# A change to a kernel

A Trainium2 kernel in raw Bass. Each change is traced through the code before it is run; then its result is given, and at the end why.

## The inputs

From the reference program:

~~~python
kernel_name = 'mk_gnn_resnorm_d2_gnn_r8_7746ac'
_drawn_inputs = setup_inputs
def setup_inputs(seed: int=0):
    np.random.seed(seed)
    _w = jnp.asarray
    def _rec_inputs():
        import jax
        import jax.numpy as jnp
        _gk = jax.random.key(seed)
        x = -0.0002117 + 1 * jax.random.normal(jax.random.fold_in(_gk, 1), (12500, 256), jnp.float32)
        src = jax.random.randint(jax.random.fold_in(_gk, 2), (200000,), 0, 12500, jnp.int32)
        dst = jax.random.randint(jax.random.fold_in(_gk, 3), (200000,), 0, 12500, jnp.int32)
        _o = jnp.argsort(dst, stable=True)
        src = src[_o]
        dst = dst[_o]
        return (x, src, dst)
    x, src, dst = _rec_inputs()
    def _L0_gnn_setup():
        import jax, jax.numpy as jnp
        import numpy as np
        N, D_DIM, K, R = (12500, 256, 4, 16)
        E_RAND = 200000
        ETA, LAM, C = (0.5, 0.1, 0.5)
        key = jax.random.key(seed)
        k1, k2, k3, k4 = jax.random.split(key, 4)
        Z = jax.random.normal(k1, (N, D_DIM), jnp.float32)
        U = jax.random.normal(k2, (K, D_DIM, R), jnp.float32) / np.float32(np.sqrt(D_DIM))
        Dmat = jax.random.normal(k3, (D_DIM, D_DIM), jnp.float32) / np.float32(np.sqrt(D_DIM))
        head_w = jnp.ones((K,), jnp.float32) / K
        rnd = jax.random.randint(k4, (2, E_RAND), 0, N)
        loops = jnp.stack([jnp.arange(N), jnp.arange(N)])
        edge_index = jnp.concatenate([rnd, loops], axis=1)
        return {'Z': Z, 'U': U, 'Dmat': Dmat, 'head_w': head_w, 'edge_index': edge_index}
    _L0_gnn_all = _L0_gnn_setup()
    _L0_gnn_in = {k: v for k, v in _L0_gnn_all.items() if k in ('U', 'Dmat', 'head_w')}
    del _L0_gnn_all
    def _L1_gnn_setup():
        import jax, jax.numpy as jnp
        import numpy as np
        N, IN_CH, HEADS, OUT_CH, E = (6250, 256, 4, 64, 100000)
        key = jax.random.key(seed)
        k1, k2, k3, k4, k5 = jax.random.split(key, 5)
        x = jax.random.normal(k1, (N, IN_CH), dtype=jnp.float32)
        edge_index = jax.random.randint(k2, (2, E), 0, N, dtype=jnp.int64)
        bw = float(np.sqrt(6.0 / (IN_CH + HEADS * OUT_CH)))
        ba = float(np.sqrt(6.0 / (HEADS + OUT_CH)))
        weight = jax.random.uniform(k3, (IN_CH, HEADS * OUT_CH), jnp.float32, -bw, bw)
        attn_l = jax.random.uniform(k4, (HEADS, OUT_CH), jnp.float32, -ba, ba)
        attn_r = jax.random.uniform(k5, (HEADS, OUT_CH), jnp.float32, -ba, ba)
        return {'x': x, 'edge_index': edge_index, 'weight': weight, 'attn_l': attn_l, 'attn_r': attn_r}
    _L1_gnn_all = _L1_gnn_setup()
    _L1_gnn_in = {k: v for k, v in _L1_gnn_all.items() if k in ('weight', 'attn_l', 'attn_r')}
    del _L1_gnn_all
    return {'x': x, 'src': src, 'dst': dst, 'L0_gnn_U': _L0_gnn_in['U'], 'L0_gnn_Dmat': _L0_gnn_in['Dmat'], 'L0_gnn_head_w': _L0_gnn_in['head_w'], 'L1_gnn_weight': _L1_gnn_in['weight'], 'L1_gnn_attn_l': _L1_gnn_in['attn_l'], 'L1_gnn_attn_r': _L1_gnn_in['attn_r']}
def setup_inputs(seed=0):
    import zlib
    import numpy as np
    out = dict(_drawn_inputs(seed))
    spreads = {'L0_gnn_head_w': (0.25, 0.6)}
    factors = {'L0_gnn_U': 2.913}
    for name, (base, spread) in spreads.items():
        noise = np.random.default_rng([zlib.crc32(name.encode()), seed]).standard_normal(out[name].shape)
        drawn = base * np.exp(spread * noise) if base else spread * noise
        out[name] = jnp.asarray(drawn.astype(out[name].dtype))
    for name, factor in factors.items():
        out[name] = (out[name] * factor).astype(out[name].dtype)
    return out
~~~

## The kernel

This version passes the check below. Parts that the changes do not touch are left out, as marked.

~~~python
from contextlib import ExitStack
import numpy as np
import concourse.bass as bass
from concourse import mybir
from concourse.alu_op_type import AluOpType as ALU
F32 = mybir.dt.float32
I32 = mybir.dt.int32
BF16 = mybir.dt.bfloat16
ACT = mybir.ActivationFunctionType
AX_X = mybir.AxisListType.X
P = 128
N = 12500
E = 200000
D = 256
DC = D // P
K, R = 4, 16
KR = K * R
H, O = 4, 64
HO = H * O
NT = -(-N // P)
ET = -(-E // P)
LASTN = N - (NT - 1) * P
B = 32
S = -(-(ET + NT) // P) * P
SG = S // P
NB = S // B
REAL = ET + NT - 1
G = 8
NG = B // G
Q = 4
NSPARE = 4
ZP = 3
AW = KR + K
XW = HO + H
WW = XW + H
NEG = -1e30
PAD = P * (NT + 2)
ETA, LAM, EPS = 0.5, 0.1, 1e-5
T7 = 7
NG7 = NT // T7
HALVES = ((0, 4), (4, T7))
YT = 2
NY = NT // YT
ADDED_BY_PE = (0, 2, 4, 6)
YB = 4
GB = 4
WARM = 64
XB = 6
L1_GROUPS = tuple((n, n + 7) for n in range(0, NT - 14, 7)) + ((NT - 14, NT - 10), (NT - 10, NT - 6), (NT - 6, NT - 3), (NT - 3, NT))
NL1 = len(L1_GROUPS)
SCAN_PARTS = tuple((c, min(c + 6, AW)) for c in range(0, AW, 6))
assert NT % YT == 0 and NY == NB - 3 and G == 2 * Q
assert NG7 // 2 == 7 and NT % (2 * T7) == 0 and S % (2 * B) == 0 and ET + NT <= S and E % P in (0, 64)
def spread(ap, axis, n):
    shape = list(ap.shape)
    shape[axis] = n
    return ap.broadcast_to(shape)
class Count:
    def __init__(self):
        self.base, self.n, self.i, self.per = 0, 0, None, 0
    def loop(self, i, per):
        self.base, self.n, self.i, self.per = self.base + self.n, 0, i, per
    def end(self, trips):
        assert self.n == self.per, (self.n, self.per)
        self.base, self.n, self.i, self.per = self.base + self.per * trips, 0, None, 0
    def next(self):
        self.n += 1
        return self.base + self.n + (self.i * self.per if self.i is not None else 0)
def program(nc, x, xT, src_rows, dst_rows, u, dmat, head_w, weight, attn_l, attn_r, out):
    ctx = ExitStack()
    with ctx:
        def sb(name, shape, dt=F32):
            return ctx.enter_context(nc.sbuf_tensor(name, shape, dt))
        def sem(name):
            return ctx.enter_context(nc.semaphore(name))
        reset_rows = nc.dram_tensor("reset_rows", (S, P), F32).ap()
        z_table = nc.dram_tensor("z_table", (NT * P, KR), F32).ap()
        xmz_table = nc.dram_tensor("xmz_table", (NT * P, D), F32).ap()
        x1_table = nc.dram_tensor("x1_table", (NT * P, D), F32).ap()
        arena = sb("arena", [P, NT * D])
        at = [0]
        def part(width):
            a = arena[:, at[0]:at[0] + width]
            at[0] += width
            assert at[0] <= NT * D
            return a
        z3 = part((NT + 1) * ZP * KR // 2).bitcast(BF16).rearrange("p (t s c) -> p t s c", s=ZP, c=KR)
        zs = part(2 * B * AW).rearrange("p (h j c) -> p h j c", h=2, j=B)
        dslot = part(S)
# ... lines 90 to 110 left out
        gT = acc[:, :, :].rearrange("p t c -> p (t c)")[:, 0:GB * 512].rearrange("p (r d) -> p r d", r=GB)
        zf = acc[:, :, :].rearrange("p t c -> p (t c)")[:, 0:NT * KR].rearrange("p (t c) -> p t c", c=KR)
        xto = sb("xto", [P, 2, T7, WW])
        xto_flat = xto[:, :, :, :].rearrange("p h t c -> p (h t c)")
# ... lines 115 to 138 left out
        below_b = sb("below_b", [P, P], BF16)
        ones_b = sb("ones_b", [P, P], BF16)
        istep = sb("istep", [P, SG])
        istep_i = sb("istep_i", [P, SG], I32)
# ... lines 143 to 166 left out
        def xpart(width):
            a = xin_flat[:, xat[0]:xat[0] + width]
            xat[0] += width
            assert xat[0] <= 2 * T7 * D
            return a
        prod = xpart(G * KR).rearrange("p (j c) -> p j c", j=G)
        fwd0, fwd, rev0, rev, xexp, eexp = [xpart(P) for _ in range(6)]
        xTb_flat = xTb[:, :, :, :].rearrange("p h t d -> p (h t d)")
# ... lines 175 to 189 left out
        mz = sb("mz", [P, DC, D])
        w3 = sb("w3", [KR, D])
        wtmp = gs
        agn = sb("agn", [P, 2, T7, KR])
        xq = [a.rearrange("p t d -> p (t d)").rearrange("p (c n) -> p c n", c=DC) for a in (xin[:, 0], xin[:, 1], xTb[:, 0], xTb[:, 1])]
        xmz = agn[:, :, :, :].rearrange("p h t c -> p (h t c)")[:, 0:YT * D]
        rec = agn[:, :, :, :].rearrange("p h t c -> p (h t c)")[:, 0:NT * K].rearrange("p (t k) -> p t k", k=K)
        lastcol = sb("lastcol", [P, SG + 1])
        aT = [sslot[0:KR, 0:T7 * P].bitcast(F32), tspace[0:KR, 0:T7 * P].bitcast(F32)]
        stats = sb("stats", [P, T7, 6])
        spare_col = sb("spare_col", [P, 2 * NL1 + 1])
# ... lines 201 to 206 left out
        psum = [ctx.enter_context(nc.psum_tensor(f"bank{i}", [P, 512], F32)) for i in range(8)]
# ... lines 208 to 225 left out
        tab_ps, tab_read = sem("tab_ps"), sem("tab_read")
# ... lines 227 to 260 left out
        FULL = E // P
        HALF = E - FULL * P
        G12 = (SG - 1) * P
        def rows_of(table, t, n):
            return table[bass.ds(t * P, n * P), :].rearrange("(t p) c -> p t c", p=P)
        def summed_by_dve(n):
            return sum(t % T7 not in ADDED_BY_PE for t in range(n + 1))
        def by_pool(u):
            return u % NSPARE == NSPARE - 1
# ... lines 270 to 275 left out
            def load_xT(g):
                sp.dma_start(xq[g % 4], xT[:, :, g * T7 * P:(g + 1) * T7 * P].rearrange("c p n -> p c n")).then_inc(x_in[g % 4], 16)
# ... lines 278 to 294 left out
            def load_resets(b, h):
                sp.dma_start(resets[:, h, 0:P], spread(reset_rows[bass.ds(b * B, B), :].rearrange("j (a e) -> j a e", a=1), 1, K)
                             ).then_inc(resets_in[h], 16)
            for b in range(2):
                load_resets(b, b)
            def load_tiles(n, h):
                sp.dma_start(xe[:, h, :, :], xT[:, :, bass.ds(n * YT * P, YT * P)].rearrange("c p n -> p c n")).then_inc(xe_in[h], 16)
            def turn(b, h, store, load):
                sp.wait_ge(x_ready, b - 1)
                load_resets(b, h)
                if store:
                    sp.wait_ge(xmz_copied, b - 1)
                    sp.dma_start(rows_of(xmz_table, (b - 2) * YT, YT), xmz.rearrange("p (t d) -> p t d", t=YT)).then_inc(xmz_out, 16)
                if load:
                    load_tiles(b - 1, 1 - h)
# ... lines 310 to 316 left out
            def load_rows(g):
                if g == NG7 - 1:
                    sp.dma_start(x1[:, g * T7:NT - 1, :], rows_of(x, g * T7, T7 - 1)).then_inc(x2_in[g], 16)
                    sp.dma_start(x1[0:LASTN, NT - 1, :], x[N - LASTN:N, :]).then_inc(x2_in[g], 16)
                else:
                    sp.dma_start(x1[:, g * T7:(g + 1) * T7, :], rows_of(x, g * T7, T7)).then_inc(x2_in[g], 16)
            def load_xmz(g):
                sp.dma_start(xmz_buf[g % XB], rows_of(xmz_table, g * T7, T7)).then_inc(xmz_in[g % XB], 16)
# ... lines 325 to 360 left out
        def _(pool):
# ... lines 362 to 372 left out
            def gather_block(h, free, steps=B):
                for g in range(NG):
                    if free is not None:
                        pool.wait_ge(parts_ready, free + g + 1)
                        nc.gpsimd.nop(nofuse=True)
                    for j in range(g * G, min((g + 1) * G, steps)):
                        pool.indirect_dma_start(zs[:, h, j, 0:KR], None, z_table,
                                                bass.IndirectOffsetOnAxis(ap=sidx[:, h, j:j + 1], axis=0)).then_inc(gathered[h][g], 16)
            for b in range(2):
# ... lines 382 to 418 left out
            for g in range(NG7):
                pool.wait_ge(rec_ready, 1 if g < 2 else 2)
                a = acc[:, g * T7:(g + 1) * T7, 0:KR].rearrange("p t (k r) -> p t k r", r=R)
                nc.gpsimd.tensor_tensor(a, a, spread(rec[:, g * T7:(g + 1) * T7, :].rearrange("p t (k a) -> p t k a", a=1), 3, R),
                                        ALU.mult).then_inc(agn_ready, 1)
# ... lines 424 to 433 left out
        def _(dve):
            vn = Count()
            PERIOD_STEPS = 3 + 9 + 3
            V = nc.vector
            V.memset(ones_b[:, :], 1.0).then_inc(ones_set, 1)
            V.memset(spare_col[:, 0:1], 1.0)
            V.memset(ones[:, :], 1.0).then_inc(v_step, 1)
# ... lines 441 to 494 left out
            def table_out_of_psum(table, w):
                for g in range(0, SG, 4):
                    m = min(4, SG - g) * P
                    last = V.tensor_copy(table[0:w, g * P:g * P + m], psum[4 + g // 4][0:w, 0:m])
                last.then_inc(tab_read, 1)
            def z_remainder(s, half):
                dve.wait_ge(z_parts, 2 * half + s + 1)
                if s == 0:
                    dve.wait_ge(z_out[half], 16 * T7)
                for t in range(half * NT // 2, (half + 1) * NT // 2, T7):
                    part = slice(t, t + T7)
                    to = zf[:, part, :] if s == 0 else z3[:, part, ZP - 1, :]
                    last = V.tensor_tensor(to, zf[:, part, :], z3[:, part, s, :], ALU.subtract)
                last.then_inc(z_rest, 1)
# ... lines 509 to 603 left out
            dve.wait_ge(prep_ps, 3)
            V.tensor_copy(w3[:, :], psum[4][0:KR, 0:D]).then_inc(prep_read, 1)
            dve.wait_ge(tab_read, 8)
            dve.wait_ge(resets_out, 16)
# ... lines 608 to 613 left out
            def copy_indices(b, h):
                V.tensor_copy(didx[:, h, :], dslot[:, bass.ds(b * B, B)]).then_inc(v_step, 1)
                dve.wait_ge(v_step, vn.next())
            def make_onehot(b, h, g, reused):
                if reused and g == 0:
                    dve.wait_ge(sums_ps, (b - 1) * (B // Q))
                for j in range(g * G, (g + 1) * G):
                    last = V.tensor_scalar(onehot[:, h, j, :], iota_b[:, :], didx[:, h, j:j + 1], None, ALU.is_equal)
                last.then_inc(onehot_ready, 1)
            def head_products(b, h, g, uses):
                dve.wait_ge(zd_ready, NG * b + g + 1)
                here = G if not (type(b) is int and b == NB - 1) else min(G, REAL - b * B - g * G)
                dve.wait_ge(gathered[h][g], 16 * (G * (uses - 1) + here))
                V.tensor_tensor(prod[:, :, :], zs[:, h, g * G:(g + 1) * G, 0:KR],
                                zd_ps[g % 2][:, :].rearrange("p (j c) -> p j c", j=G), ALU.mult).then_inc(zd_used, 1)
                dve.wait_ge(zd_used, NG * b + g + 1)
# ... lines 630 to 636 left out
            def copy_next_indices(b, h):
                V.tensor_copy(sidx[:, h, :], sslot[:, bass.ds(b * B, B)]).then_inc(idx_ready, 1)
            def by_head(row, k):
                return row.rearrange("a (j k) -> a j k", k=K)[:, :, k]
            def begin_scan(b):
                dve.wait_ge(keep_ready, b + 1)
                for c0, c1, r in ((0, KR, R), (KR, AW, 1)):
                    k1 = keepf[:, c0:c1, 1].rearrange("p (k r) -> p k r", r=r)
                    f = fac[:, :].rearrange("p (k a) -> p k a", a=1)
                    scaled = V.scalar_tensor_tensor(k1, spread(f, 2, r) if r > 1 else f, 1.0, k1, ALU.add, ALU.mult)
                scaled.then_inc(v_step, 1)
                dve.wait_ge(v_step, vn.next())
                dve.wait_ge(sums_copied, (b + 1) * (B // Q))
            def scan_parts(to, parts):
                for c0, c1 in parts:
                    part_done = V.tensor_tensor_scan(to[:, c0:c1, :].rearrange("p c j -> p (c j)"), keepf[:, c0:c1, :].rearrange("p c j -> p (c j)"),
                                                     sums[:, c0:c1, :].rearrange("p c j -> p (c j)"), 0.0, ALU.mult, ALU.add)
                return part_done
            def end_scan(b, frm):
                dve.wait_ge(scan_done, b + 1)
                V.tensor_copy(sums[:, :, 0], frm[:, :, B]).then_inc(v_step, 1)
                dve.wait_ge(v_step, vn.next())
            def scan_steps(b, first):
                begin_scan(b)
                if not first:
                    dve.wait_ge(state_stored, B * b)
                scan_parts(state, SCAN_PARTS).then_inc(scan_done, 1)
                end_scan(b, state)
            def period(b, h, uses, reused=True, more_idx=True, more=True):
# ... lines 666 to 668 left out
                def next_onehot(g):
                    if more:
                        make_onehot(b + 1, 1 - h, g, reused)
                        return
                    if g == 0:
                        begin_scan(b - 1)
                    n = len(SCAN_PARTS) // NG
                    part_done = scan_parts(state_a, SCAN_PARTS[g * n:(g + 1) * n])
                    if g == NG - 1:
                        part_done.then_inc(scan_done, 1)
                        end_scan(b - 1, state_a)
                for g in range(NG):
                    head_products(b, h, g, uses)
                if more_idx:
                    copy_next_indices(b + 2, h)
                dve.wait_ge(resets_in[h], 16 * uses)
                V.tensor_reduce(inmin[:, :], rs[:, 1:P], AX_X, ALU.min)
                dve.wait_ge(lt_ready, b + 1)
                V.tensor_tensor_scan(fwd0, rs[:, 0:P], mid_ps[:, 0:P], NEG, ALU.add, ALU.max).then_inc(ends_ready, 1)
                if more:
                    copy_indices(b + 1, 1 - h)
                next_onehot(0)
                dve.wait_ge(ends_row, b + 1)
                V.tensor_copy(rows[0:1, :, :].rearrange("a n q -> a (n q)"), row_ps[0:1, 0:3 * P])
                V.tensor_copy(carry[0:1, 0:K], carry[0:1, P:P + K]).then_inc(v_step, 1)
                dve.wait_ge(v_step, vn.next())
                V.tensor_tensor(rmin[0:1, :], rows[0:1, 1, :], rows[0:1, 2, :], ALU.min)
                V.tensor_tensor(rnext[0:1, 0:P - K], rows[0:1, 1, 0:P - K], rows[0:1, 2, K:P], ALU.add).then_inc(v_step, 1)
                dve.wait_ge(v_step, vn.next())
                for k in range(K):
                    last = V.tensor_tensor_scan(by_head(carry[0:1, K:P + K], k), by_head(rmin[0:1, :], k), by_head(rows[0:1, 0, :], k),
                                                carry[0:1, k:k + 1], ALU.add, ALU.max)
                last.then_inc(carry_ready, 1)
                next_onehot(1)
                dve.wait_ge(carry_col, b + 1)
                V.tensor_copy(ccol[:, :], row_ps[:, 384:385]).then_inc(v_step, 1)
                dve.wait_ge(v_step, vn.next())
                V.tensor_tensor_scan(fwd, rs[:, 0:P], mid_ps[:, 0:P], ccol[:, :], ALU.add, ALU.max).then_inc(v_step, 1)
                dve.wait_ge(v_step, vn.next())
                V.tensor_tensor_scan(rev0[:, ::-1], rs_rev, fwd[:, ::-1], NEG, ALU.add, ALU.max).then_inc(heads_ready, 1)
                next_onehot(2)
                dve.wait_ge(heads_row, b + 1)
                for k in range(K):
                    last = V.tensor_tensor_scan(by_head(back[0:1, :], k)[:, ::-1], by_head(rnext[0:1, :], k)[:, ::-1],
                                                by_head(row_ps[0:1, 0:P], k)[:, ::-1], NEG, ALU.add, ALU.max)
                last.then_inc(v_step, 1)
                dve.wait_ge(v_step, vn.next())
                V.tensor_tensor(backx[0:1, 0:P - K], back[0:1, K:P], rows[0:1, 2, K:P], ALU.add).then_inc(back_ready, 1)
                V.tensor_tensor(ratio[0:1, 0, :], carry[0:1, 0:K], rows[0:1, 2, 0:K], ALU.add).then_inc(v_step, 1)
                next_onehot(3)
                dve.wait_ge(v_step, vn.next())
                V.tensor_tensor(ratio[0:1, 0, :], ratio[0:1, 0, :], back[0:1, 0:K], ALU.subtract)
                dve.wait_ge(back_col, b + 1)
                V.tensor_copy(dcol[:, :], row_ps[:, 385:386]).then_inc(v_step, 1)
                dve.wait_ge(v_step, vn.next())
                V.tensor_tensor_scan(rev[:, ::-1], rs_rev, fwd[:, ::-1], dcol[:, :], ALU.add, ALU.max).then_inc(v_step, 1)
                dve.wait_ge(v_step, vn.next())
                V.tensor_tensor(xexp, mid_ps[:, 0:P], rev, ALU.subtract).then_inc(x_ready, 1)
                if not first and more:
                    scan_steps(b - 1, type(b) is int and b == 1)
                dve.wait_ge(et_ready, b + 1)
                V.tensor_copy(zs[:, h, :, KR:AW], mid_ps[:, 0:P].rearrange("p (j k) -> p j k", k=K)).then_inc(weights_read, 1)
                dve.wait_ge(weights_read, b + 1)
                for g in range(NG):
                    z = zs[:, h, g * G:(g + 1) * G, 0:KR].rearrange("p j (k r) -> p j k r", r=R)
                    w = spread(mid_ps[:, g * G * K:(g + 1) * G * K].rearrange("p (j k a) -> p j k a", k=K, a=1), 3, R)
                    V.tensor_tensor(z, z, w, ALU.mult).then_inc(weighted, 1)
                dve.wait_ge(scale_ready, b + 1)
                V.tensor_scalar(fac[:, :], row_ps[:, 386:386 + K], 1.0, first_col[:, h:h + 1], ALU.subtract, ALU.mult).then_inc(v_step, 1)
                dve.wait_ge(v_step, vn.next())
                for s, rounded, left in ((0, hi_ready, rest_ready), (1, mid_ready, parts_ready)):
                    for g in range(NG):
                        js = slice(g * G, (g + 1) * G)
                        dve.wait_ge(rounded, NG * b + g + 1)
                        V.tensor_tensor(zs[:, h, js, :] if s == 0 else wparts[:, js, ZP - 1, :], zs[:, h, js, :], wparts[:, js, s, :],
                                        ALU.subtract).then_inc(left, 1)
            copy_indices(0, 0)
            for g in range(NG):
                make_onehot(0, 0, g, False)
            period(0, 0, 1, reused=False)
            period(1, 1, 1)
            with nc.vector.Fori(1, NB // 2 - 1) as i:
                vn.loop(i - 1, 2 * PERIOD_STEPS)
                for h in range(2):
                    period(2 * i + h, h, i + 1)
                vn.end(NB // 2 - 2)
            period(NB - 2, 0, NB // 2, more_idx=False)
            period(NB - 1, 1, NB // 2, more_idx=False, more=False)
            begin_scan(NB - 1)
            dve.wait_ge(state_stored, B * (NB - 2))
            scan_parts(state, SCAN_PARTS).then_inc(scan_done, 1)
            dve.wait_ge(last_stored[0], B - B // NSPARE)
            dve.wait_ge(last_stored[1], B // NSPARE)
            dve.wait_ge(xmz_out, 16 * NY)
            for t0, t1 in ((0, 2 * T7), (2 * T7, NT)):
                V.tensor_scalar(rec[:, t0:t1, :], acc[:, t0:t1, KR:AW], 1e-16, None, ALU.add).then_inc(v_step, 1)
                dve.wait_ge(v_step, vn.next())
                V.reciprocal(rec[:, t0:t1, :], rec[:, t0:t1, :]).then_inc(rec_ready, 1)
            def inverse_variance(h, m, ready):
                V.tensor_scalar(rstd[:, h, 0:m, 2], mv[:, h, 0:m, 1], EPS, None, ALU.add).then_inc(v_step, 1)
                dve.wait_ge(v_step, vn.next())
                V.reciprocal(rstd[:, h, 0:m, 2], rstd[:, h, 0:m, 2]).then_inc(ready, 1)
            def norm_bias(h, m, g, rooted, ready):
                dve.wait_ge(rooted, g + 1)
                V.scalar_tensor_tensor(rstd[:, h, 0:m, 1], mv[:, h, 0:m, 0], -1.0, rstd[:, h, 0:m, 0], ALU.mult, ALU.mult).then_inc(ready, 1)
            def row(n):
                return x1[:, n, :]
            def add_rows(n):
                g, t = n // T7, n % T7
                summed = psum[2 + n % YB][:, 0:D] if t in ADDED_BY_PE else xmz_buf[g % XB][:, t, :]
                return V.scalar_tensor_tensor(row(n), summed, 0.0, row(n), ALU.max, ALU.add)
            added = 0
            for k in range(NT + 6):
                if k < NT:
                    g, t = k // T7, k % T7
                    if t == 0:
                        dve.wait_ge(x2_in[g], 16 if g < NG7 - 1 else 32)
                        dve.wait_ge(xmz_in[g % XB], 16 * (g // XB + 1))
                    dve.wait_ge(y_ps, k + 1)
                    if t not in ADDED_BY_PE:
                        b = xmz_buf[g % XB][:, t, :]
                        V.tensor_tensor(b, psum[2 + k % YB][:, 0:D], b, ALU.add).then_inc(y_summed, 1)
                if 1 <= k <= NT:
                    n = k - 1
                    if n % T7 not in ADDED_BY_PE:
                        dve.wait_ge(y_summed, summed_by_dve(n))
                        add_rows(n).then_inc(y_added, 1)
                if k < NT and t in ADDED_BY_PE:
                    add_rows(k).then_inc(y_added, 1)
                if 2 <= k <= NT + 1:
                    n = k - 2
                    dve.wait_ge(y_added, n + 1)
                    V.nop(nofuse=True)
                    V.bn_stats(stats[:, n % T7, :], row(n)).then_inc(stats_ready, 1)
                if 3 <= k <= NT + 2:
                    n = k - 3
                    dve.wait_ge(stats_ready, n + 1)
                    V.nop(nofuse=True)
                    last = V.bn_aggr(mv[:, n // T7 % 2, n % T7, :], stats[:, n % T7, :])
                    if n % T7 == T7 - 1:
                        g = n // T7
                        last.then_inc(v_step, 1)
                        dve.wait_ge(v_step, vn.next())
                        if g >= 2:
                            dve.wait_ge(x1_ready, (g - 1) * T7)
                        inverse_variance(g % 2, T7, var_ready)
                if k >= T7 + 4 and (k - 4) % T7 == 0:
                    g = (k - 4) // T7 - 1
                    norm_bias(g % 2, T7, g, rstd_ready, nb_ready)
            def attend_group(g, n0, n1):
                h, m = g % 2, n1 - n0
                z = lg[:, h, 0:m, :]
                rowsg = xto[:, h, 0:m, 0:HO].rearrange("p t (h o) -> p t h o", h=H)
                dve.wait_ge(xt1_copied, n1)
                V.scalar_tensor_tensor(z, xto[:, h, 0:m, HO:XW], 0.01, xto[:, h, 0:m, HO:XW], ALU.mult, ALU.max).then_inc(v_step, 1)
                dve.wait_ge(v_step, vn.next())
                V.tensor_reduce(lmax[:, 0:m, 0:1], z, AX_X, ALU.max).then_inc(v_step, 1)
                dve.wait_ge(v_step, vn.next())
                V.tensor_tensor(z, z, spread(lmax[:, 0:m, 0:1], 2, H), ALU.subtract).then_inc(lg_ready, 1)
                if g >= 1:
                    norm_bias(1 - h, L1_GROUPS[g - 1][1] - L1_GROUPS[g - 1][0], g - 1, rstd2_ready, nb2_ready)
                dve.wait_ge(lg_exp, g + 1)
                V.tensor_reduce(lmax[:, 0:m, 0:1], z, AX_X, ALU.add).then_inc(v_step, 1)
                dve.wait_ge(v_step, vn.next())
                V.reciprocal(lmax[:, 0:m, 1:2], lmax[:, 0:m, 0:1]).then_inc(v_step, 1)
                dve.wait_ge(v_step, vn.next())
                V.tensor_tensor(z, z, spread(lmax[:, 0:m, 1:2], 2, H), ALU.mult).then_inc(v_step, 1)
                dve.wait_ge(v_step, vn.next())
                for t0 in range(0, m, 2):
                    ts = slice(t0, min(t0 + 2, m))
                    last = V.tensor_tensor(rowsg[:, ts], rowsg[:, ts], spread(z[:, ts, :].rearrange("p t (h a) -> p t h a", a=1), 3, O), ALU.mult)
                last.then_inc(v_step, 1)
                dve.wait_ge(v_step, vn.next())
                V.tensor_reduce(tmp[:, 0:m, :], rowsg.rearrange("p t h o -> p t o h"), AX_X, ALU.add).then_inc(xt_used, 1)
                dve.wait_ge(xt_used, g + 1)
                y = x1[:, n0:n1, :].rearrange("p t (h o) -> p t h o", h=H)
                for t0 in range(0, m, 2):
                    ts = slice(t0, min(t0 + 2, m))
                    last = V.tensor_tensor(y[:, ts], y[:, ts], spread(tmp[:, ts, :].rearrange("p t (a o) -> p t a o", a=1), 2, H), ALU.add)
                last.then_inc(v_step, 1)
                dve.wait_ge(v_step, vn.next())
                V.nop(nofuse=True)
                for t in range(m):
                    last = V.bn_stats(stats[:, t, :], row(n0 + t))
                last.then_inc(v_step, 1)
                dve.wait_ge(v_step, vn.next())
                V.nop(nofuse=True)
                for t in range(m):
                    last = V.bn_aggr(mv[:, h, t, :], stats[:, t, :])
                last.then_inc(v_step, 1)
                dve.wait_ge(v_step, vn.next())
                if g >= 2:
                    dve.wait_ge(out_ready, g - 1)
                inverse_variance(h, m, var2_ready)
            dve.wait_ge(table_out, 16 * NG7)
            for g, (n0, n1) in enumerate(L1_GROUPS):
                attend_group(g, n0, n1)
            g, (n0, n1) = NL1 - 1, L1_GROUPS[-1]
            norm_bias(g % 2, n1 - n0, g, rstd2_ready, nb2_ready)
        @block.tensor
        def _(pe):
            T = nc.tensor
            def steps_of(b, g):
                _, tiles = nc.values_load_multi_w_load_instructions(
                    trow[0:1, bass.ds(b * B + g * G, G)], engines=[mybir.EngineType.PE], min_val=0, max_val=NT,
                    skip_runtime_bounds_check_because="the vector engine has clamped the node tile")
                return tiles
            def project_group(g):
                pe.wait_ge(x_in[g % 4], 16 * (g // 4 + 1))
                if g >= 4:
                    pe.wait_ge(zf_copied, g - 3)
                T.nop(nofuse=True)
                for t in range(T7):
                    for c in range(DC):
                        last = T.matmul(psum[g % 4][:, t * KR:(t + 1) * KR], xq[g % 4][:, c, t * P:(t + 1) * P],
                                        ur[:, c, :, :].rearrange("p k r -> p (k r)"), start=(c == 0), stop=(c == DC - 1))
                last.then_inc(zf_ps, 1)
            def count_ends():
                pe.wait_ge(ends_made, 1)
                for g in range(SG):
                    last = T.matmul(psum[4][:, 0:SG], ulo[:, g, :], uhi[:, g, :], start=(g == 0), stop=(g == SG - 1))
                last.then_inc(ends_ps, 1)
                pe.wait_ge(ends_read, 1)
                T.matmul(psum[5][:, 0:SG], below_b[:, :], ends_b[:, :], start=True, stop=True)
                T.matmul(psum[5][:, P:P + SG], ones_b[:, :], ends_b[:, :], start=True, stop=True).then_inc(count_ps, 1)
            def transpose_table(table):
                for g in range(SG):
                    last = T.transpose(psum[4 + g // 4][:, (g % 4) * P:(g % 4 + 1) * P], table[:, g, :], ident[:, :])
                last.then_inc(tab_ps, 1)
            def keep_busy(n):
                for _ in range(n):
                    T.matmul(psum[7][:, 0:P], ones_b[:, :], ones_b[:, :], start=True, stop=True)
            pe.wait_ge(ones_set, 1)
            keep_busy(WARM)
            pe.wait_ge(consts, 1)
            pe.wait_ge(u_in, 16 * DC)
            project_group(0)
            count_ends()
            for g in range(1, 8):
                project_group(g)
            pe.wait_ge(srcf_ready, 1)
            transpose_table(srcf)
            for g in range(8, NG7):
                project_group(g)
            pe.wait_ge(dloc_ready, 1)
            pe.wait_ge(tab_read, 1)
            T.matmul(psum[7][:, 0:SG], shift[:, :], lastcol[:, 1:SG + 1], start=True, stop=False)
            T.matmul(psum[7][:, 0:SG], corner[:, :], lastcol[:, 0:SG], start=False, stop=True).then_inc(plast_ready, 1)
            pe.wait_ge(tab_read, 2)
            transpose_table(dloc)
            pe.wait_ge(tab_read, 3)
            for g in range(SG):
                last = T.matmul(psum[4 + g // 4][0:1, (g % 4) * P:(g % 4 + 1) * P], tstep[:, g:g + 1], ident[:, :], start=True, stop=True)
            last.then_inc(tab_ps, 1)
            pe.wait_ge(keeprow_ready, 1)
            for n in range(0, S, 512):
                m = min(512, S - n)
                T.matmul(psum[4 + n // 512][:, 0:m], ones[0:1, :], keeprow[0:1, n:n + m], start=True, stop=True).then_inc(bcast_ready, 1)
            pe.wait_ge(tab_read, 7)
            T.transpose(psum[4][:, 0:P], okrow[:, 0, :], ident[:, :])
            T.transpose(psum[4][:, P:2 * P], okrow[:, 1, :], ident[:, :]).then_inc(tab_ps, 1)
            pe.wait_ge(weights_in, 16 * 5)
            pe.wait_ge(tab_read, 8)
            T.matmul(psum[7][:, :], ones[0:1, :], attn[0:1, :], start=True, stop=True)
            for a in range(DC):
                for c in range(DC):
                    T.matmul(psum[4][:, a * D:(a + 1) * D], dm[:, c, a * P:(a + 1) * P], dm[:, c, :], start=(c == 0), stop=(c == DC - 1))
            pe.wait_ge(prep_read, 2)
            T.matmul(psum[5][:, 0:K], ones[0:1, :], hw[0:1, 1, :], start=True, stop=True).then_inc(prep_ps, 1)
            pe.wait_ge(prep_read, 3)
            for a in range(DC):
                for c in range(DC):
                    last = T.matmul(psum[6][:, a * D:(a + 1) * D], gs[:, c, a * P:(a + 1) * P], dm[:, c, :], start=(c == 0), stop=(c == DC - 1))
            last.then_inc(prep_ps, 1)
            pe.wait_ge(prep_read, 5)
            for c in range(DC):
                last = T.matmul(psum[4][0:KR, 0:D], wur[:, c, :, :].rearrange("p k r -> p (k r)"), mz[:, c, :], start=(c == 0), stop=(c == DC - 1))
            last.then_inc(prep_ps, 1)
            pe.wait_ge(prep_read, 6)
            def transpose_onehots(b, h, g):
                if g >= 2 or not (type(b) is int and b == 0):
                    pe.wait_ge(oneT_ready, NG * b + g - 1)
                pe.wait_ge(onehot_ready, NG * b + g + 1)
                for u in range(G):
                    last = T.transpose(tr_ps[g % 2][:, u * P:(u + 1) * P], onehot[:, h, g * G + u, :], ident_b[:, :])
                last.then_inc(oneT_ps, 1)
            def expand(b, g):
                tiles = steps_of(b, g)
                if g >= 2 or not (type(b) is int and b == 0):
                    pe.wait_ge(zd_used, NG * b + g - 1)
                pe.wait_ge(oneT_ready, NG * b + g + 1)
                for u in range(G):
                    for s in range(ZP):
                        last = T.matmul(zd_ps[g % 2][:, u * KR:(u + 1) * KR], onehotT[:, g * G + u, :],
                                        z3[:, bass.ds(tiles[u], 1), s, :].rearrange("p a c -> p (a c)"), start=(s == 0), stop=(s == ZP - 1))
                last.then_inc(zd_ready, 1)
            def add_up(b, h, q0, q1):
                for q in range(q0, q1):
                    if q >= 2 or not (type(b) is int and b == 0):
                        pe.wait_ge(sums_copied, (B // Q) * b + q - 1)
                    if q % 2 == 0:
                        pe.wait_ge(parts_ready, NG * b + q // 2 + 1)
                    for u in range(q * Q, (q + 1) * Q):
                        for s in range(ZP):
                            last = T.matmul(sum_ps[q % 2][:, (u % Q) * AW:(u % Q + 1) * AW], onehot[:, h, u, :], wparts[:, u, s, :],
                                            start=(s == 0), stop=(s == ZP - 1))
                    last.then_inc(sums_ps, 1)
            def period(b, h, xe_uses=None, more=True, dense=True):
                def next_transposes(g):
                    if more:
                        transpose_onehots(b + 1, 1 - h, g)
                def multiply_x(t):
                    for c in range(DC):
                        last = T.matmul(zd_ps[1][:, t * D:(t + 1) * D], xe[:, 1 - h, c, t * P:(t + 1) * P], mz[:, c, :],
                                        start=(c == 0), stop=(c == DC - 1))
                    if t == YT - 1:
                        last.then_inc(xmz_ps, 1)
                pe.wait_ge(logits_ready, b + 1)
                T.transpose(mid_ps[:, 0:P], logits[:, h, :], ident[:, :]).then_inc(lt_ready, 1)
                pe.wait_ge(ends_ready, b + 1)
                T.matmul(row_ps[0:1, 0:P], fwd0[:, P - 1:P], ident[:, :], start=True, stop=True)
                T.matmul(row_ps[0:1, P:2 * P], inmin[:, :], ident[:, :], start=True, stop=True)
                T.matmul(row_ps[0:1, 2 * P:3 * P], resets[:, h, 0:1], ident[:, :], start=True, stop=True).then_inc(ends_row, 1)
                next_transposes(0)
                pe.wait_ge(carry_ready, b + 1)
                T.matmul(row_ps[:, 384:385], carry[0:1, 0:P], ones[0:1, 0:1], start=True, stop=True).then_inc(carry_col, 1)
                next_transposes(1)
                pe.wait_ge(heads_ready, b + 1)
                T.matmul(row_ps[0:1, 0:P], rev0[:, 0:1], ident[:, :], start=True, stop=True).then_inc(heads_row, 1)
                next_transposes(2)
                pe.wait_ge(back_ready, b + 1)
                T.matmul(row_ps[:, 385:386], backx[0:1, :], ones[0:1, 0:1], start=True, stop=True).then_inc(back_col, 1)
                next_transposes(3)
                if dense:
                    pe.wait_ge(xe_in[1 - h], 16 * xe_uses)
                    multiply_x(0)
                pe.wait_ge(e_ready, b + 1)
                T.transpose(mid_ps[:, 0:P], eexp, ident[:, :]).then_inc(et_ready, 1)
                pe.wait_ge(ratio_ready, b + 1)
                T.matmul(row_ps[:, 386:386 + K], ones[0:1, :], ratio[0:1, 1, :], start=True, stop=True).then_inc(scale_ready, 1)
                if dense:
                    multiply_x(1)
                if more:
                    expand(b + 1, 0)
                    if dense:
                        pe.wait_ge(xmz_copied, b)
                    expand(b + 1, 1)
                add_up(b, h, 0, 2)
                if more:
                    expand(b + 1, 2)
                add_up(b, h, 2, 4)
                if more:
                    expand(b + 1, 3)
                add_up(b, h, 4, 8)
            for g in range(NG):
                transpose_onehots(0, 0, g)
            pe.wait_ge(z_rest, 4)
            for g in range(NG):
                expand(0, g)
            period(0, 0, dense=False)
            period(1, 1, 1)
            with nc.tensor.Fori(1, NB // 2 - 1) as i:
                for h in range(2):
                    period(2 * i + h, h, i + h)
            period(NB - 2, 0, dense=False)
            period(NB - 1, 1, more=False, dense=False)
            def transpose_sums(g):
                pe.wait_ge(agn_ready, g + 1)
                if g >= 1:
                    pe.wait_ge(aT_ready, 2 * g)
                T.nop(nofuse=True)
                for t in range(T7):
                    last = T.transpose(psum[t // 4][0:KR, (t % 4) * P:(t % 4 + 1) * P], acc[:, g * T7 + t, 0:KR], ident[:, :])
                    if t in (3, T7 - 1):
                        last.then_inc(aT_ps, 1)
            pe.wait_ge(scan_done, NB)
            keep_busy(WARM)
            transpose_sums(0)
            transpose_sums(1)
            for n in range(NT):
                g, t = n // T7, n % T7
                if n >= YB:
                    if (n - YB) % T7 in ADDED_BY_PE:
                        pe.wait_ge(y_added, n - YB + 1)
                    else:
                        pe.wait_ge(y_summed, summed_by_dve(n - YB))
                if t % 4 == 0:
                    pe.wait_ge(aT_ready, 2 * g + t // 4 + 1)
                by_pe = t in ADDED_BY_PE
                last = T.matmul(psum[2 + n % YB][:, 0:D], aT[g % 2][:, t * P:(t + 1) * P], w3[:, :], start=True, stop=not by_pe)
                if by_pe:
                    if t == ADDED_BY_PE[0]:
                        pe.wait_ge(xmz_in[g % XB], 16 * (g // XB + 1))
                    last = T.matmul(psum[2 + n % YB][:, 0:D], ident[:, :], xmz_buf[g % XB][:, t, :], start=False, stop=True)
                last.then_inc(y_ps, 1)
                if t == 0 and 1 <= g < NG7 - 1:
                    transpose_sums(g + 1)
            def transpose_rows(n):
                h, t = n // T7 % 2, n % T7
                pe.wait_ge(rows_in[h][t], 32 * (n // (2 * T7) + 1))
                if n >= GB:
                    pe.wait_ge(gT_ready, n - GB + 1)
                for a, rows_of_tile in enumerate((xin, xTb)):
                    for c in range(DC):
                        last = T.transpose(gT_bank[n % GB][:, (a * DC + c) * P:(a * DC + c + 1) * P], rows_of_tile[:, h, t, c * P:(c + 1) * P], ident[:, :])
                last.then_inc(gT_ps, 1)
            def project_rows(n):
                if n >= YB:
                    pe.wait_ge(xt1_copied, n - YB + 1)
                pe.wait_ge(gT_ready, n + 1)
                to = psum[2 + n % YB]
                for c in range(DC):
                    T.matmul(to[:, 0:XW], gT[:, n % GB, (DC + c) * P:(DC + c + 1) * P], wx[:, c, 0:XW], start=(c == 0), stop=False)
                for c in range(DC):
                    last = T.matmul(to[:, HO:XW], gT[:, n % GB, c * P:(c + 1) * P], wx[:, c, XW:WW], start=False, stop=(c == DC - 1))
                last.then_inc(xt1_ps, 1)
            for n in range(NT + GB - 1):
                if n < NT:
                    transpose_rows(n)
                if n >= GB - 1:
                    project_rows(n - GB + 1)
        @block.scalar
        def _(act):
            A = nc.scalar
            def copy_z(g):
                act.wait_ge(zf_ps, g + 1)
                A.activation(zf[:, g * T7:(g + 1) * T7, :].rearrange("p t c -> p (t c)"), psum[g % 4][:, 0:T7 * KR], ACT.Copy).then_inc(zf_copied, 1)
            def z_part(s, half):
                ts = slice(half * NT // 2, (half + 1) * NT // 2)
                if s == 1:
                    act.wait_ge(z_rest, 2 * half + 1)
                else:
                    act.wait_ge(zf_copied, (half + 1) * T7)
                A.activation(z3[:, ts, s, :], zf[:, ts, :], ACT.Copy).then_inc(z_parts, 1)
            for g in range(8):
                copy_z(g)
            z_part(0, 0)
            for g in range(8, 11):
                copy_z(g)
            z_part(1, 0)
            for g in range(11, NG7):
                copy_z(g)
            z_part(0, 1)
            z_part(1, 1)
            act.wait_ge(prep_read, 1)
# ... lines 1114 to 1127 left out
            def copy_onehots(b, h, g):
                if not (type(b) is int and b == 0):
                    act.wait_ge(zd_ready, NG * (b - 1) + g + 1)
                act.wait_ge(oneT_ps, NG * b + g + 1)
                if g == 0:
                    A.activation(first_col[:, h:h + 1], tr_ps[0][:, 0:1], ACT.Copy)
                A.activation(onehotT[:, g * G:(g + 1) * G, :].rearrange("p j e -> p (j e)"), tr_ps[g % 2][:, :], ACT.Copy).then_inc(oneT_ready, 1)
            def copy_keeps(b):
                A.activation(keepf[:, :, 1:B + 1], spread(keep[:, bass.ds(b * B, B)].rearrange("p (a j) -> p a j", a=1), 1, AW),
                             ACT.Copy).then_inc(keep_ready, 1)
            def copy_sums(b, first, last):
                if last:
                    act.wait_ge(scan_done, b)
                    copy_keeps(b)
                if not first:
                    act.wait_ge(scan_done, b)
                for q in range(B // Q):
                    act.wait_ge(sums_ps, (B // Q) * b + q + 1)
                    A.activation(sums[:, :, 1 + q * Q:1 + (q + 1) * Q].rearrange("p c j -> p j c"),
                                 sum_ps[q % 2][:, 0:Q * AW].rearrange("p (j c) -> p j c", c=AW), ACT.Copy).then_inc(sums_copied, 1)
                if not last:
                    copy_keeps(b)
# ... lines 1150 to 1208 left out
            def root(g, h, m, variance, ready):
                act.wait_ge(variance, g + 1)
                A.activation(rstd[:, h, 0:m, 0], rstd[:, h, 0:m, 2], ACT.Sqrt).then_inc(ready, 1)
            def copy_sums_T(g):
                if g >= 2:
                    act.wait_ge(y_ps, (g - 1) * T7)
                for q in range(2):
                    act.wait_ge(aT_ps, 2 * g + q + 1)
                    n = 4 if q == 0 else T7 - 4
                    A.activation(aT[g % 2][:, q * 4 * P:(q * 4 + n) * P], psum[q][0:KR, 0:n * P], ACT.Copy).then_inc(aT_ready, 1)
            def norm_row(n, h, t):
                return A.activation(x1[:, n, :], x1[:, n, :], ACT.Identity, bias=rstd[:, h, t, 1:2], scale=rstd[:, h, t, 0:1])
# ... lines 1221 to 1229 left out
            def copy_rows_T(n):
                act.wait_ge(gT_ps, n + 1)
                if n >= GB:
                    act.wait_ge(xt1_ps, n - GB + 1)
                A.activation(gT[:, n % GB, :], gT_bank[n % GB][:, :], ACT.Copy).then_inc(gT_ready, 1)
            def copy_xt(n, g, n0):
                act.wait_ge(xt1_ps, n + 1)
                if n == n0 and g >= 2:
                    act.wait_ge(xt_used, g - 1)
                A.activation(xto[:, g % 2, n - n0, 0:XW], psum[2 + n % YB][:, 0:XW], ACT.Copy).then_inc(xt1_copied, 1)
            def exp_logits(g, n0, n1):
                act.wait_ge(lg_ready, g + 1)
                z = lg[:, g % 2, 0:n1 - n0, :]
                A.activation(z, z, ACT.Exp).then_inc(lg_exp, 1)
            def load_function(f, column):
                A.activation(spare_col[:, column:column + 1], spare_col[:, 0:1], f)
            def finish_group(g, n0, n1):
                act.wait_ge(nb2_ready, g + 1)
                for n in range(n0, n1):
                    last = norm_row(n, g % 2, n - n0)
                last.then_inc(out_ready, 1)
# ... lines 1251 to 1268 left out
_INS = ["x", "src", "dst", "L0_gnn_U", "L0_gnn_Dmat", "L0_gnn_head_w", "L1_gnn_weight", "L1_gnn_attn_l", "L1_gnn_attn_r"]
def kernel(**inputs):
# ... lines 1271 to 1279 left out
    for name, a in laid.items():
        arrays[f"in_{name}"] = a
        args.append(nc.dram_tensor(f"in_{name}", a.shape, mybir.dt.from_np(a.dtype), kind="ExternalInput").ap())
    out = nc.dram_tensor("out_0", (N, D), F32, kind="ExternalOutput").ap()
# ... lines 1284 to 1287 left out
~~~

## The check

Each version is built for the chip and then run in the instruction-level simulator with its race detector on. The run must end, and the outputs must be finite and agree with the reference within bounds. A version can fail by a data race, a semaphore race, a deadlock, NaN or inf, wrong values, a read of memory that it has not written, or a refusal by the build. The simulator fills memory that was never written with NaN and refuses most reads of bytes that still belong to an earlier tile.

## Change 1, to the kernel above

~~~diff
--- before.py
+++ after.py
@@ -901,15 +901,18 @@
             pe.wait_ge(ones_set, 1)
             keep_busy(WARM)
             pe.wait_ge(consts, 1)
+            keep_busy(WARM)
+            count_ends()
+            keep_busy(WARM // 4)
             pe.wait_ge(u_in, 16 * DC)
-            project_group(0)
-            count_ends()
-            for g in range(1, 8):
+            for g in range(8):
                 project_group(g)
+                keep_busy(WARM // 8)
             pe.wait_ge(srcf_ready, 1)
             transpose_table(srcf)
             for g in range(8, NG7):
                 project_group(g)
+                keep_busy(WARM // 8)
             pe.wait_ge(dloc_ready, 1)
             pe.wait_ge(tab_read, 1)
             T.matmul(psum[7][:, 0:SG], shift[:, :], lastcol[:, 1:SG + 1], start=True, stop=False)
~~~

### Trace

1. Diff, in order.
 - Prelude: `keep_busy(WARM)` after `pe.wait_ge(consts, 1)` writes `psum[7][:, 0:P]` from `ones_b`.
 - `count_ends()` moves ahead of the `u_in` wait and `project_group(0)`. It touches banks 4 and 5 and the semaphores `ends_made`, `ends_ps`, `ends_read`, `count_ps`.
 - `keep_busy(WARM // 4)`: 16 matmuls to bank 7.
 - Groups 0 to 7: each is followed by 8 matmuls to `psum[7][:, 0:P]`.
 - Groups 8 to 13, after `transpose_table(srcf)`: each is followed by 8 matmuls to `psum[7][:, 0:P]`.

2. Constants: NT = 98, ET = 1563, ET + NT = 1661, so S = 1664, SG = 13, NB = 52, NG7 = 14. WARM // 4 = 16 and WARM // 8 = 8.

3. Operands of the added matmuls. `ones_b` is BF16 [128,128], written by `V.memset(ones_b[:, :], 1.0).then_inc(ones_set, 1)`, and PE has passed `pe.wait_ge(ones_set, 1)`. The output is 128 fp32 columns of one bank. The operands are legal and written.

4. Does moving `count_ends` create a cycle? It waits for `ends_made`, then for `ends_read`. What it now precedes is `project_group(0)`, whose `zf_ps` of 1 lets ACT run `copy_z(0)`. The printed remainder work needs `z_parts`, and `z_part(0, 0)` waits for `zf_copied` 7, which already came after `count_ends` in the old order. The producers of `ends_made` and `ends_read` lie in left-out lines, so a dependence on `zf_ps` 1 cannot be excluded completely, but no printed line makes one. The counts of all these semaphores are unchanged.

5. Is bank 5 or 4 at risk from the move? `project_group` writes `psum[g % 4]`, banks 0 to 3 only, and `count_ends` still precedes `transpose_table(srcf)`. No new pairing appears there.

6. Bank 7 before the table: the added matmuls of the prelude and groups 0 to 7 all write bank 7 on PE, from one queue. The Trainium skill's TensorE page says matmuls start and complete in program order. No printed reader of bank 7 precedes the srcf table, so these close as PE against PE.

7. Bank 7 in the table: `transpose_table` writes `psum[4 + g // 4][:, (g % 4) * P:(g % 4 + 1) * P]`.
 - g = 0: bank 4, columns 0:128.
 - g = 6: bank 5, columns 256:384.
 - g = 12: 4 + 3 = bank 7, columns 0:128.
 The increment `last.then_inc(tab_ps, 1)` then publishes it. These are exactly the columns that `keep_busy` writes.

8. Reader: `table_out_of_psum` runs g = 0, 4, 8, 12. On g = 12, m = min(4, 1) * 128 = 128, so VectorE copies `psum[7][0:w, 0:128]`, as its last copy, and only then does `last.then_inc(tab_read, 1)`. The call itself is left out, but `pe.wait_ge(tab_read, 1)` guards the later `T.matmul(psum[7][:, 0:SG], shift...)`, which is the guard for this bank.

9. Question: is the first new `keep_busy(WARM // 8)` after group 8 ordered behind that read? PE's sequence is the transposes, `project_group(8)`, 8 matmuls into bank 7, and so on to group 13, then `dloc_ready`, then `tab_read` 1. So the guard comes after all 48 added matmuls.

10. Could a wait inside `project_group` imply `tab_read`? It waits for `x_in[g % 4]` and `zf_copied` at g - 3: 5 for group 8, 8 for group 11, 10 for group 13. `zf_copied` 10 is `copy_z(9)` on ACT. Ahead of it ACT ran `copy_z` 0 to 8 and `z_part(0, 0)`, which wait for `zf_ps` and `zf_copied`. ACT's first wait on VectorE, `z_rest` in `z_part(1, 0)`, comes after `copy_z(10)`. So this path never passes through VectorE. The SP side that fills `x_in` is partly left out; its printed load carries no `tab_read`. Nothing shown orders the two.

11. Correction to step 6's scope: it closes only for groups 0 to 7. From group 8 on, bank 7 holds the live table. PE's ones-by-ones product (128.0 everywhere) overwrites columns 0:128 while VectorE may be reading them or has yet to read them. The PSUM page of the Trainium skill also makes a TensorE write with a VectorE read in one bank and quadrant a collision that hardware does not arbitrate. The four copies put bank 7 last, which widens the window.

12. Later uses: after `tab_read` 1, the `plast` matmuls, the dloc table and the `tstep` rows keep their waits and have no added matmuls among them.

13. Weighing: the leading fault is the unordered overwrite of `psum[7][:, 0:P]` by the filler matmuls after group 8, against VectorE's copy of srcf's thirteenth block. The missing order holds on every schedule. Wrong source indices would be its consequence, behind the race detector. A deadlock from the moved `count_ends` is only remotely possible. The forecast is a data race.

Verdict before the run: it fails with a data race (chance of passing: 4 in 100).

### Result

The version failed with a data race.

~~~text
PsumBankConflict: PSUM bank conflict (core 0): PE WRITE(bank7) and the earlier DVE READ(bank7) both use PSUM bank 7, partitions 0-31, and nothing orders them: the earlier instruction is DVE instruction #51 and engine PE is only synchronized with DVE instructions through #47.
Prior Instruction I-2264 : DVE TensorCopy out=[dt.int32@sslot_set+1536:[[1664, 128], [1, 128]]] in=[dt.float32@bank7_set:[[512, 128], [1, 128]]]  update:S[tab_read]++1
Current Instruction I-5535 :  PE Matmult out=[dt.float32@bank7_set:[[512, 128], [1, 128]]] in=[dt.bfloat16@ones_b_set:[[128, 128], [1, 128]], dt.bfloat16@ones_b_set:[[128, 128], [1, 128]]] start_tensor_calc=True stop_tensor_calc=True tile_size=(128, 128) tile_position=(0, 0) 
~~~

## Trying a fix

Steps 9 to 11 found it: DVE instruction #51 is the bank 7 copy that raises `tab_read`, and PE, synchronized only through #47, overwrites that bank from `ones_b`. The first filler after `project_group(8)` needs `tab_read` 1; banks 0 to 6 hold projections or table.

~~~diff
--- before.py
+++ after.py
@@ -913,4 +913,6 @@
             for g in range(8, NG7):
                 project_group(g)
+                if g == 8:
+                    pe.wait_ge(tab_read, 1)
                 keep_busy(WARM // 8)
             pe.wait_ge(dloc_ready, 1)
~~~

Every later filler now follows the last table copy, whose increment the wait counts. The new risk is a deadlock if VectorE needs group 9 or later before that copy. The four copies fit #48 to #51, directly after #47, so only `tab_ps` likely stands before them, and PE has issued its increment. Later `tab_read` increments still follow `plast_ready`. A hidden fault from the moved `count_ends` is possible but unlikely. Chance of passing: 87 in 100.

The patched version passed the check.

The run confirms that one `tab_read` wait orders the fillers after groups 8 to 13 behind the table copy, without a deadlock; the patched version was not run on a chip. That VectorE needed no later group first was argued partly from left-out lines. The patch cures the fault and keeps every filler. It gives up the freedom of groups 9 to 13 to run ahead of that copy; dropping only the second loop's fillers would also remove the conflict, since PE would then write bank 7 next only after its old `tab_read` wait; that variant was not run.

## Why change 1 failed

The deciding rule, in the message and on the Trainium skill's PSUM page, is that two engines on one bank and quadrant need an order. In the passing kernel nothing wrote bank 7 between the srcf table's transpose and `pe.wait_ge(tab_read, 1)`, so that wait was enough to protect the copy.

A chip would be exposed too: the same page says overlapping accesses raise `PSUM_COLLISION` and colliding reads mostly return wrong data, and a filler landing before the copy would replace indices by 128.0. Whether the two accesses would meet on a chip was not measured.

The trace in hindsight. The forecast was right. Steps 7 to 10 decided it and hold: block 12 in bank 7, its VectorE reader, the late `tab_read` wait, and the `zf_copied` path that does not pass through VectorE. Steps 4, 8 and 10 leaned partly on left-out lines: the producers of `ends_made` and `ends_read`, the table call, and the SP loads. The message confirms the table copy and the missing order. The patched version keeps the moved `count_ends()` and passed, so the doubt of step 4 about a cycle is settled for the checker.

To carry over. When filler matmuls are added to keep TensorE busy, check whether another engine has yet to read or write their scratch PSUM bank, at any columns of the same partitions, and whether a wait for that access stands before the filler.
